# Rebalancing block placement onto GpSimd, moving the last tile's variance onto ScalarE, and splitting the final store

A Trainium2 kernel in raw Bass, reviewed for correctness before it was run.

## The reference

~~~python
import numpy as np
import jax
import jax.numpy as jnp
def _softmax(x, axis=-1):
    return jax.nn.softmax(x, axis=axis)
def _gelu(x):
    return jax.nn.gelu(x, approximate=True)
def _silu(x):
    return jax.nn.silu(x)
def _sigmoid(x):
    return jax.nn.sigmoid(x)
def _layernorm(x, axis=-1, eps=1e-05):
    m = jnp.mean(x, axis=axis, keepdims=True)
    v = jnp.var(x, axis=axis, keepdims=True)
    return (x - m) / jnp.sqrt(v + eps)
def _scatter_add(tgt, idx, src, axis=0):
    return tgt.at[idx].add(src)
def _segment_sum(src, seg, n):
    return jax.ops.segment_sum(src, seg, n)
kernel_name = 'mk_seq_preln_d1_jaxref_r8_221f88'
def setup_inputs(seed: int=0):
    np.random.seed(seed)
    _w = jnp.asarray
    def _L0_attn_setup():
        import jax, jax.numpy as jnp
        import numpy as np
        EPS = 1e-05
        def layernorm(x, g, b):
            m = jnp.mean(x, axis=-1, keepdims=True)
            v = jnp.mean(jnp.square(x - m), axis=-1, keepdims=True)
            return (x - m) * jax.lax.rsqrt(v + EPS) * g + b
        def delta(x, gates_w, gates_b, lr_w, lr_b, out_w, out_b):
            N, T, C = x.shape
            qkv = x @ gates_w + gates_b
            q, k, v = jnp.split(qkv, 3, axis=-1)
            lr = x @ lr_w + lr_b
            k = k / jnp.linalg.norm(k, axis=-1, keepdims=True)
            K = jnp.tril(jnp.einsum('ntc,nsc->nts', k, k), k=-1)
            A = K + jnp.eye(T, dtype=x.dtype)
            u = jax.scipy.linalg.solve_triangular(A, v, lower=True)
            score = jnp.einsum('nsk,ntk->nst', q, k)
            y = jnp.einsum('nst,ntv->nsv', score, lr * u)
            return y @ out_w + out_b
        def mlp(x, w1, b1, w2, b2):
            return jax.nn.relu(x @ w1 + b1) @ w2 + b2
        N, T, C = (8, 256, 128)
        key = jax.random.key(seed)
        ks = jax.random.split(key, 16)
        s = 0.02
        return {'x': jax.random.normal(ks[0], (N, T, C), jnp.float32), 'dn_g': jnp.ones((C,), jnp.float32), 'dn_b': jnp.zeros((C,), jnp.float32), 'gates_w': jax.random.normal(ks[1], (C, 3 * C), jnp.float32) * s, 'gates_b': jnp.zeros((3 * C,), jnp.float32), 'lr_w': jax.random.normal(ks[2], (C, 1), jnp.float32) * s, 'lr_b': jnp.zeros((1,), jnp.float32), 'out_w': jax.random.normal(ks[3], (C, C), jnp.float32) * s, 'out_b': jnp.zeros((C,), jnp.float32), 'mn_g': jnp.ones((C,), jnp.float32), 'mn_b': jnp.zeros((C,), jnp.float32), 'w1': jax.random.normal(ks[4], (C, C), jnp.float32) * s, 'b1': jnp.zeros((C,), jnp.float32), 'w2': jax.random.normal(ks[5], (C, C), jnp.float32) * s, 'b2': jnp.zeros((C,), jnp.float32)}
    _L0_attn_in = _L0_attn_setup()
    def _L0_ffn_setup():
        import jax, jax.numpy as jnp
        import numpy as np
        B, S, H, E = (2, 1024, 128, 8)
        SCALE = 0.5
        key = jax.random.key(seed)
        k1, k2 = jax.random.split(key)
        x = jax.random.normal(k1, (B, S, H), dtype=jnp.float32)
        gate_w = jax.random.normal(k2, (E, H), dtype=jnp.float32) * 0.02
        coeff = SCALE * (1.0 + 0.05 * jnp.arange(E, dtype=jnp.float32))
        expert_w = coeff[:, None, None] * jnp.eye(H, dtype=jnp.float32)
        return {'x': x, 'gate_w': gate_w, 'expert_w': expert_w}
    _L0_ffn_in = _L0_ffn_setup()
    _d = {'L0_attn_x': _L0_attn_in['x'], 'L0_attn_dn_g': _L0_attn_in['dn_g'], 'L0_attn_dn_b': _L0_attn_in['dn_b'], 'L0_attn_gates_w': _L0_attn_in['gates_w'], 'L0_attn_gates_b': _L0_attn_in['gates_b'], 'L0_attn_lr_w': _L0_attn_in['lr_w'], 'L0_attn_lr_b': _L0_attn_in['lr_b'], 'L0_attn_out_w': _L0_attn_in['out_w'], 'L0_attn_out_b': _L0_attn_in['out_b'], 'L0_attn_mn_g': _L0_attn_in['mn_g'], 'L0_attn_mn_b': _L0_attn_in['mn_b'], 'L0_attn_w1': _L0_attn_in['w1'], 'L0_attn_b1': _L0_attn_in['b1'], 'L0_attn_w2': _L0_attn_in['w2'], 'L0_attn_b2': _L0_attn_in['b2'], 'L0_ffn_gate_w': _L0_ffn_in['gate_w'], 'L0_ffn_expert_w': _L0_ffn_in['expert_w']}
    _x0 = _d['L0_attn_x']
    _d['L0_attn_x'] = jax.random.normal(jax.random.fold_in(jax.random.key(seed), 1), (4, 1024, 128), dtype=_x0.dtype)
    del _x0
    return _d
def reference(L0_attn_x, L0_attn_dn_g, L0_attn_dn_b, L0_attn_gates_w, L0_attn_gates_b, L0_attn_lr_w, L0_attn_lr_b, L0_attn_out_w, L0_attn_out_b, L0_attn_mn_g, L0_attn_mn_b, L0_attn_w1, L0_attn_b1, L0_attn_w2, L0_attn_b2, L0_ffn_gate_w, L0_ffn_expert_w):
    def _L0_attn_ref(x, dn_g, dn_b, gates_w, gates_b, lr_w, lr_b, out_w, out_b, mn_g, mn_b, w1, b1, w2, b2):
        import jax, jax.numpy as jnp
        import numpy as np
        EPS = 1e-05
        def layernorm(x, g, b):
            m = jnp.mean(x, axis=-1, keepdims=True)
            v = jnp.mean(jnp.square(x - m), axis=-1, keepdims=True)
            return (x - m) * jax.lax.rsqrt(v + EPS) * g + b
        def delta(x, gates_w, gates_b, lr_w, lr_b, out_w, out_b):
            N, T, C = x.shape
            qkv = x @ gates_w + gates_b
            q, k, v = jnp.split(qkv, 3, axis=-1)
            lr = x @ lr_w + lr_b
            k = k / jnp.linalg.norm(k, axis=-1, keepdims=True)
            K = jnp.tril(jnp.einsum('ntc,nsc->nts', k, k), k=-1)
            A = K + jnp.eye(T, dtype=x.dtype)
            u = jax.scipy.linalg.solve_triangular(A, v, lower=True)
            score = jnp.einsum('nsk,ntk->nst', q, k)
            y = jnp.einsum('nst,ntv->nsv', score, lr * u)
            return y @ out_w + out_b
        def mlp(x, w1, b1, w2, b2):
            return jax.nn.relu(x @ w1 + b1) @ w2 + b2
        x = x + delta(layernorm(x, dn_g, dn_b), gates_w, gates_b, lr_w, lr_b, out_w, out_b)
        x = x + mlp(layernorm(x, mn_g, mn_b), w1, b1, w2, b2)
        return x
    def _L0_ffn_ref(x, gate_w, expert_w):
        import jax, jax.numpy as jnp
        import numpy as np
        B, S, H, E = (2, 1024, 128, 8)
        SCALE = 0.5
        scores = jnp.einsum('bsh,eh->bse', x, gate_w)
        chosen = jnp.argmax(scores, axis=-1)
        onehot = jax.nn.one_hot(chosen, gate_w.shape[0], dtype=x.dtype)
        expert_out = jnp.einsum('bsh,efh->bsef', x, expert_w)
        return x + jnp.einsum('bsef,bse->bsf', expert_out, onehot)
    x = L0_attn_x
    x = x + _L0_attn_ref(_layernorm(x, axis=-1), L0_attn_dn_g, L0_attn_dn_b, L0_attn_gates_w, L0_attn_gates_b, L0_attn_lr_w, L0_attn_lr_b, L0_attn_out_w, L0_attn_out_b, L0_attn_mn_g, L0_attn_mn_b, L0_attn_w1, L0_attn_b1, L0_attn_w2, L0_attn_b2)
    x = x + _L0_ffn_ref(_layernorm(x, axis=-1), L0_ffn_gate_w, L0_ffn_expert_w)
    return x
_drawn_inputs = setup_inputs
def setup_inputs(seed=0):
    import zlib
    import numpy as np
    out = dict(_drawn_inputs(seed))
    spreads = {'L0_attn_dn_g': (1.0, 0.6),
     'L0_attn_dn_b': (0.0, 0.8),
     'L0_attn_gates_b': (0.0, 0.1),
     'L0_attn_out_b': (0.0, 0.1),
     'L0_attn_mn_g': (1.0, 0.6),
     'L0_attn_mn_b': (0.0, 0.8),
     'L0_attn_b1': (0.0, 0.8),
     'L0_attn_b2': (0.0, 0.1)}
    factors = {'L0_attn_w1': 3.55, 'L0_attn_w2': 2.748, 'L0_ffn_gate_w': 3.439}
    for name, (base, spread) in spreads.items():
        noise = np.random.default_rng([zlib.crc32(name.encode()), seed]).standard_normal(out[name].shape)
        drawn = base * np.exp(spread * noise) if base else spread * noise
        out[name] = jnp.asarray(drawn.astype(out[name].dtype))
    for name, factor in factors.items():
        out[name] = (out[name] * factor).astype(out[name].dtype)
    return out
~~~

## The kernel before

This version passed the check below.

Parts that the change does not touch are left out, as marked.

~~~python
from contextlib import ExitStack
import concourse.bass as bass
from concourse import mybir
P = 128
Q = 32
EPS = 1e-5
ALU = mybir.AluOpType
ACT = mybir.ActivationFunctionType
AX_X = mybir.AxisListType.X
AX_XY = mybir.AxisListType.XY
F32 = mybir.dt.float32
I32 = mybir.dt.int32
def delta_block_kernel(
    nc: bass.Bass,
    x: bass.AP, dn_g: bass.AP, dn_b: bass.AP, gates_w: bass.AP, gates_b: bass.AP,
    lr_w: bass.AP, lr_b: bass.AP, out_w: bass.AP, out_b: bass.AP,
    mn_g: bass.AP, mn_b: bass.AP, w1: bass.AP, b1: bass.AP, w2: bass.AP, b2: bass.AP,
    gate_w: bass.AP, expert_w: bass.AP,
    out: bass.AP,
):
    NS, L, C = x.shape
    E, F, _ = expert_w.shape
    T = L // P
    NB = P // Q
    TN = T * NS
    NG = 2
    TG = T // NG
    GN = TG * NS
    VW = C + 1
    EH = E // 2
    KW = Q // 2
    assert C == P and F == P and NS == 4 and TN == Q and E == 8 and GN == KW
    PARTS = ((0, 1), (1, 2), (2, 3), (3, 4), (4, 6), (6, 8))
    PART = [j for j, (lo, hi) in enumerate(PARTS) for _ in range(lo, hi)]
    ALL, LOW, HIGH = (0, 1, 2, 3), (0, 1), (2, 3)
    XH_POOL = [()] + [LOW] * (TG - 1) + [(0, 1, 2)] * TG
    XH_ACT = [LOW] + [(2,)] * (TG - 1) + [()] * TG
    XH_DVE = [HIGH] + [(3,)] * (T - 1)
    x_v = x.rearrange("n (t p) c -> p t n c", p=P)
    out_v = out.rearrange("n (t p) c -> p t n c", p=P)
    with ExitStack() as ctx:
        def sb(name, shape, dtype=F32):
            return ctx.enter_context(nc.sbuf_tensor(name, shape, dtype))
        def sem(name):
            return ctx.enter_context(nc.semaphore(name))
        ps = ctx.enter_context(nc.psum_tensor("ps", [P, 8, 512], F32))
# ... lines 47 to 68 left out
        PLACE = (1, 0) + tuple(range(2, E))
        COLS = [slice(0, E + F)] + [slice(E + e * F, E + min(e + 2, E) * F) for e in range(1, E, 2)]
# ... lines 71 to 76 left out
        gg_all = sb("gg_all", [P, T, NS, P])
        tt_all = sb("tt_all", [P, T, NS, P])
        da_all = sb("da_all", [2 * Q, T, NS, 2 * Q])
        st = sb("st", [P, 3, T, NS, 6])
        mv = sb("mv", [P, 3, T, NS, 2])
        ab, sd = sb("ab", [P, T, 2, NS]), sb("sd", [P, T, 2, NS])
        rr, nb = sb("rr", [P, T, 2, NS]), sb("nb", [P, T, 2, NS])
        sd2, rr2 = sb("sd2", [P, 2, T, NS]), sb("rr2", [P, 2, T, NS])
        nb2 = sb("nb2", [P, T, NS])
        gd = [sb(f"gd{g}", [P, GN, Q]) for g in range(NG)]
        lt, lts = sb("lt", [P, Q, Q]), sb("lts", [P, Q, Q])
        xi = [sb(f"xi{g}", [P, Q, KW]) for g in range(NG)]
        prod = sb("prod", [P, 2, Q * KW // 4 + Q])
        rd = sb("rd", [P, Q])
        nkl = [sb(f"nkl{g}", [P, Q]) for g in range(NG)]
        nk = [sb(f"nk{g}", [P, Q]) for g in range(NG)]
        d_all = [sb(f"d_all{g}", [P, GN, Q]) for g in range(NG)]
        dT_all = [sb(f"dT_all{g}", [P, GN, Q]) for g in range(NG)]
        yT = [sb(f"yT{s}", [P, NS, Q]) for s in range(2)]
# ... lines 96 to 127 left out
        gd_sent = [sem(f"gd_sent{g}") for g in range(NG)]
        gd_copied, gd_act, gd_pool = sem("gd_copied"), sem("gd_act"), sem("gd_pool")
        lt_done, rd_done, nkl_done, elim = sem("lt_done"), sem("rd_done"), sem("nkl_done"), sem("elim")
        dT_done, d_done, nk_done = sem("dT_done"), sem("d_done"), sem("nk_done")
        odd_sent, zero_sent, two_sent, rest_sent = [[sem(f"{name}_sent{g}") for g in range(NG)]
                                                    for name in ("odd", "zero", "two", "rest")]
        wq_mm, wq_ready, gate_mm, gate_ready = sem("wq_mm"), sem("wq_ready"), sem("gate_mm"), sem("gate_ready")
        ewT_mm, ewT_ready, ewC_mm, ewC_ready, ewC_done = (sem("ewT_mm"), sem("ewT_ready"), sem("ewC_mm"), sem("ewC_ready"),
                                                          sem("ewC_done"))
        tt_act = sem("tt_act")
        ya_mm, yb_mm, za_mm, zb_mm, y64_mm, t12_mm = (sem("ya_mm"), sem("yb_mm"), sem("za_mm"), sem("zb_mm"),
                                                      sem("y64_mm"), sem("t12_mm"))
        ya_ready, za_ready, y64_ready = sem("ya_ready"), sem("za_ready"), sem("y64_ready")
        yb_ready, zb_ready, t12_ready = [[sem(f"{name}_ready{g}") for g in range(2)] for name in ("yb", "zb", "t12")]
        ks_mm, rv_ready, w_mm, w_ready, lrw_ready = (sem("ks_mm"), sem("rv_ready"), sem("w_mm"), sem("w_ready"),
                                                     sem("lrw_ready"))
        s_mm, s_ready, m_mm = sem("s_mm"), sem("s_ready"), sem("m_mm")
        h_dve, h_pool, xb2_ready = sem("h_dve"), sem("h_pool"), sem("xb2_ready")
        lrw_last, mm_ready, mw_mm, gn_mm = sem("lrw_last"), sem("mm_ready"), sem("mw_mm"), sem("gn_mm")
        mw_ready, gn_ready = [[sem(f"{name}_ready{pair}") for pair in range(2)] for name in ("mw", "gn")]
        dl_mm, h2_ready, xb_ready = sem("dl_mm"), sem("h2_ready"), sem("xb_ready")
        hst_done, hmv_done, hsd_done, hrr_done, hnb_done = (sem("hst_done"), sem("hmv_done"), sem("hsd_done"),
                                                            sem("hrr_done"), sem("hnb_done"))
        tn_ready, tT_mm, tT_ready = sem("tn_ready"), sem("tT_mm"), sem("tT_ready")
        hid_mm, hid_ready, out_mm, x1_ready = sem("hid_mm"), sem("hid_ready"), sem("out_mm"), sem("x1_ready")
        x1T_mm, x1T_ready, max_done, mask_ready = (sem("x1T_mm"), sem("x1T_ready"), sem("max_done"),
                                                   sem("mask_ready"))
        xst_done, xmv_done, xsd_done, xrr_done = sem("xst_done"), sem("xmv_done"), sem("xsd_done"), sem("xrr_done")
        ex_mm, picked, default_set, scaled, added, last_added, stored = (
            sem("ex_mm"), sem("picked"), sem("default_set"), sem("scaled"), sem("added"), sem("last_added"), sem("stored"))
        def parts(j):
            m, w = Q - 1 - j, j // 2 + 1
            top = m if m * w < Q else (m + 1) // 2
            return [(half, lo, hi) for half, lo, hi in ((0, j + 1, j + 1 + top), (1, j + 1 + top, Q)) if hi > lo]
        ELIM = 4 + sum(2 * len(parts(j)) for j in range(Q - 1))
        def part(j):
            w = COLS[j].stop - COLS[j].start
# ... lines 165 to 168 left out
        block = ctx.enter_context(nc.Block())
        def earlier(eng, semaphore, value):
            if value > 0:
                eng.wait_ge(semaphore, value)
        def joined(eng, pair, t):
            if t > TG:
# ... lines 175 to 181 left out
        def upto(t, of):
            return NS * t + of[-1] + 1
        def by_block(t, g, r, b, lo=0, hi=TG):
            return t[r, TG * g + lo:TG * g + hi, :, Q * b:Q * b + Q].rearrange("p t n c -> p (t n) c")
        def both(n):
            return ps[:, 4 + n // 2, 2 * C * (n % 2):2 * C * (n % 2) + 2 * C]
        @block.sync
        def _(sp):
            sp.dma_start(x_all[:, 0, 0:2], x_v[:, 0, 0:2]).then_inc(x_loaded[0], 16)
            sp.dma_start(x_all[:, 0, 2:4], x_v[:, 0, 2:4]).then_inc(x_half, 16)
            ew_v = expert_w.rearrange("e f h -> f e h")
            for t in range(1, T):
                sp.dma_start(x_all[:, t], x_v[:, t]).then_inc(x_loaded[t], 16)
                if t < 3:
                    e = slice(E - EH * t, E - EH * (t - 1))
                    sp.dma_start(ew[:, e, :], ew_v[:, e, :]).then_inc(ew_loaded[t - 1], 16)
            for dst, src in ((wall[:, 0:C], gates_w[:, 0:C]), (wall[:, 2 * C:3 * C], gates_w[:, 2 * C:3 * C]),
                             (wall[:, 3 * C:3 * C + 1], lr_w), (ball[:, 0:3 * C], gates_b.unsqueeze(0)),
                             (ball[:, 3 * C:3 * C + 1], lr_b.unsqueeze(0))):
                sp.dma_start(dst, src).then_inc(v_loaded, 16)
            sp.dma_start(gw[:, :], gate_w).then_inc(e_loaded, 16)
            for dst, src in ((wo[:, :], out_w), (w1s[:, :], w1), (w2s[:, :], w2), (bob[:, :], out_b.partition_broadcast(P)),
                             (b2s[:, :], b2.partition_broadcast(P)), (vec[1][0:1, :], mn_g.unsqueeze(0)),
                             (vec[1][1:2, :], mn_b.unsqueeze(0)), (vec[1][2:3, :], b1.unsqueeze(0))):
                sp.dma_start(dst, src).then_inc(w_loaded, 16)
            for t in range(T):
                if t in (TG - 2, TG - 1):
                    continue
                sp.wait_ge(g_ready, t + 1)
                for b in range(NB):
                    r = slice(Q * b, Q * b + Q)
                    sp.dma_start(gd[t // TG][r, t % TG * NS:t % TG * NS + NS, :],
                                 gg_all[r, t, :, Q * b:Q * b + Q]).then_inc(gd_sent[t // TG], 16)
            sp.wait_ge(tt_clear, 2)
            for g in range(NG):
                def turned(b, lo):
                    r = slice(Q * b, Q * b + Q)
                    return by_block(tt_all, g, r, b, lo), dT_all[g][r, lo * NS:GN]
                def plain(b, lo):
                    r = slice(Q * b, Q * b + Q)
                    return by_block(da_all, g, r, b, lo), d_all[g][r, lo * NS:GN]
                sp.wait_ge(d_done, g + 1)
                dst, src = plain(1, 0)
                sp.dma_start(dst, src).then_inc(rest_sent[g], 16)
                sp.wait_ge(dT_done, g + 1)
                for (dst, src), sent in ((turned(2, 0), two_sent), (turned(1, 1), odd_sent), (turned(3, 1), odd_sent),
                                         (turned(0, 0), rest_sent), (plain(0, 1), zero_sent)):
                    sp.dma_start(dst, src).then_inc(sent[g], 16)
            for t in range(T - 1):
                sp.wait_ge(added, t + 1)
                sp.dma_start(out_v[:, t], x_all[:, t]).then_inc(stored, 16)
            for half, ready, value in ((0, added, T), (1, last_added, 1)):
                sp.wait_ge(ready, value)
                n = slice(2 * half, 2 * half + 2)
                sp.dma_start(out_v[:, T - 1, n], x_all[:, T - 1, n]).then_inc(stored, 16)
            sp.wait_ge(stored, 16 * (T + 1))
        @block.gpsimd
        def _(pool):
            nc.gpsimd.memset(ident[:], 0.0).then_inc(zeroed, 1)
            nc.gpsimd.memset(cent[:], 1.0 / C).then_inc(zeroed, 1)
            nc.gpsimd.memset(onec[:], 1.0)
            nc.gpsimd.memset(epsc[:], EPS).then_inc(consts_ready, 1)
            pool.wait_ge(zeroed, 1)
            nc.gpsimd.affine_select(out=ident[:], in_=ident[:], compare_op=ALU.not_equal, fill=1.0, base=0,
                                    pattern=[[-1, P]], channel_multiplier=1).then_inc(ident_ready, 1)
            pool.wait_ge(ident_ready, 1)
            pool.wait_ge(zeroed, 2)
            nc.gpsimd.tensor_tensor(cent[:], ident[:], cent[:], ALU.subtract).then_inc(cent_ready, 1)
            for t in range(3, T):
                last = nc.gpsimd.memset(tt_all[:, t], 0.0)
            last.then_inc(tt_clear, 1)
            pool.wait_ge(xh_dve, len(XH_DVE[0]))
            for g in range(NG):
                nc.gpsimd.memset(xi[g][:], 0.0).then_inc(xi_ready, 1)
            for t in range(1, T):
                pool.wait_ge(rr_done, PART[t] + 1)
                for n in XH_POOL[t]:
                    nc.gpsimd.tensor_scalar(xh[:, t, n], x_all[:, t, n], mv[:, 0, t, n, 0:1], rr[:, t, 1, n:n + 1],
                                            ALU.subtract, ALU.mult).then_inc(xh_pool, 1)
                if t == TG:
                    pool.wait_ge(g_ready, TG - 1)
                    pool.wait_ge(xh_pool, sum(len(XH_POOL[i]) for i in range(t + 1)))
                    for b in LOW:
                        r = slice(Q * b, Q * b + Q)
                        nc.gpsimd.tensor_copy(gd[0][r, (TG - 2) * NS:(TG - 1) * NS, :],
                                              gg_all[r, TG - 2, :, Q * b:Q * b + Q]).then_inc(gd_pool, 1)
                    pool.wait_ge(gd_pool, len(LOW))
            nc.gpsimd.memset(da_all[0:Q, :, :, Q:2 * Q].rearrange("p t n c -> p (t n) c"), 0.0).then_inc(da_clear, 1)
            pool.wait_ge(dT_done, NG)
            pool.wait_ge(w_loaded, 16 * 8)
            nc.gpsimd.tensor_scalar(bob[:], bob[:], 1.0 / C, None, ALU.mult).then_inc(bo_ready, 1)
            for q in range(2):
                lo = E + EH * F * q
                pool.wait_ge(ewC_ready, q + 1)
                w = ewC[:, lo:lo + EH * F].rearrange("p (e f) -> p e f", e=EH)
                nc.gpsimd.tensor_tensor(w, w, cent[:, :].unsqueeze(1).broadcast_to([P, EH, F]), ALU.add).then_inc(ewC_done, 1)
            pool.wait_ge(xT_mm, T)
            pool.wait_ge(first_rr, 1)
            for t in range(T):
                for n in LOW:
# ... lines 282 to 284 left out
            def xb2_(t):
                pool.wait_ge(h_pool, t + 1)
                pool.wait_ge(h_dve, t + 1)
                nc.gpsimd.tensor_tensor(x_all[:, t], x_all[:, t], b2s[:, :].unsqueeze(1).broadcast_to([P, NS, C]),
                                        ALU.add).then_inc(xb2_ready, 1)
            def xb_(t, of=ALL):
                pool.wait_ge(h2_ready, upto(t, of))
                pool.wait_ge(xb2_ready, t + 1)
                nc.gpsimd.tensor_tensor(x_all[:, t, span(of)], x_all[:, t, span(of)], h_all[:, t, span(of)],
                                        ALU.add).then_inc(xb_ready, len(of))
            def add_(t):
                pool.wait_ge(scaled, t + 1)
                n = span(LOW if t == T - 1 else ALL)
                nc.gpsimd.tensor_tensor(x_all[:, t, n], x_all[:, t, n], sel[t % 2][:, n], ALU.add).then_inc(added, 1)
            pool.wait_ge(h_dve, 4)
            xb2_(0)
            xb2_(1)
            pool.wait_ge(h_dve, 6)
            xb2_(2)
            xb2_(3)
            pool.wait_ge(hnb_done, 2)
            xb_(0, LOW)
            pool.wait_ge(hnb_done, NS)
            xb_(0, HIGH)
            xb_(1)
# ... lines 310 to 318 left out
        def _(act):
# ... lines 320 to 323 left out
            def root(j):
                lo, hi = PARTS[j]
                act.wait_ge(ab_done, j + 1)
                nc.scalar.activation(sd[:, lo:hi, 1], ab[:, lo:hi, 1], ACT.Sqrt).then_inc(sd_done, 1)
            def xh_(t):
                act.wait_ge(nb_done, PART[t] + 1)
                for n in XH_ACT[t]:
                    nc.scalar.activation(xh[:, t, n], x_all[:, t, n], ACT.Identity, bias=nb[:, t, 1, n:n + 1],
                                         scale=rr[:, t, 1, n:n + 1]).then_inc(xh_act, 1)
            def xnT_(t):
                act.wait_ge(xT_mm, t + 1)
                nc.scalar.activation(rows(xnT_all[:, t]), ps[:, 0, :], ACT.Identity, bias=onec[:, 0:1]).then_inc(xnT_ready, 1)
            def kT_(t):
                act.wait_ge(kT_mm, t + 1)
                nc.scalar.activation(rows(kT_all[:, t]), ps[:, 1, :], ACT.Identity, bias=kb).then_inc(kT_ready, 1)
            def k_(t):
                act.wait_ge(k_mm, t + 1)
# ... lines 341 to 361 left out
            def nkl_(g):
                act.wait_ge(lt_done, g + 1)
                nc.scalar.activation(nkl[g][:], diagonal(lt), ACT.Sqrt).then_inc(nkl_done, 1)
            root(0)
            xh_(0)
# ... lines 367 to 412 left out
            def ewC_(q):
                act.wait_ge(ewC_mm, q + 1)
                lo = E + EH * F * q
                nc.scalar.copy(ewC[:, lo:lo + EH * F], ps[:, 6 + q, :]).then_inc(ewC_ready, 1)
            def plain_place(g):
                act.wait_ge(d_done, g + 1)
                nc.scalar.copy(by_block(da_all, g, slice(0, Q), 0, 0, 1), d_all[g][0:Q, 0:NS]).then_inc(tt_act, 1)
            def odd_place(g):
                act.wait_ge(dT_done, g + 1)
                act.wait_ge(tt_clear, 2)
                for b in (1, 3):
                    r = slice(Q * b, Q * b + Q)
                    last = nc.scalar.copy(by_block(tt_all, g, r, b, 0, 1), dT_all[g][r, 0:NS])
                last.then_inc(tt_act, 1)
            def ya(t):
                act.wait_ge(ya_mm, t + 1)
                nc.scalar.copy(yT[t % 2][0:Q].rearrange("p n c -> p (n c)"), ps[0:Q, 6, 0:NS * Q]).then_inc(ya_ready, 1)
            def yb(t):
                act.wait_ge(yb_mm, t + 1)
                nc.scalar.copy(yT[t % 2][2 * Q:3 * Q].rearrange("p n c -> p (n c)"),
# ... lines 433 to 451 left out
            def rv0(n):
                act.wait_ge(nk_done, 1)
                act.wait_ge(v_ready, 1)
                nc.scalar.mul(rv[:, n], v_all[:, 0, n, 0:C], nk[0][:, n:n + 1]).then_inc(rv_ready, 1)
            ewT_(0)
            ewT_(1)
# ... lines 458 to 462 left out
            k_(4)
            v_(2)
            for n in range(NS):
                rv0(n)
            k_(5)
            v_(3)
            ewC_(1)
            k_(6)
            v_(4)
            plain_place(0)
            odd_place(0)
            ya(0)
            yb(0)
            k_(7)
            zb(0)
            za(0)
            v_(5)
            y64_(0)
            ya(1)
            yb(1)
            act.wait_ge(first_ab, 1)
            nc.scalar.activation(sd[:, :, 0], ab[:, :, 0], ACT.Sqrt).then_inc(first_sd, 1)
            t12(0)
            v_(6)
# ... lines 487 to 549 left out
                act.wait_ge(m_mm, pair + 1)
                nc.scalar.copy(mm[:, span(of)], ps[:, 4 + pair, :].rearrange("p (n c) -> p n c", n=2)[:, :, C:2 * C]
                               ).then_inc(mm_ready, 1)
            act.wait_ge(mw_mm, 1)
            nc.scalar.copy(mw[:, 0:2], tiles(6)[:, 0:2]).then_inc(mw_ready[0], 1)
            def hroot(t, of=ALL):
                act.wait_ge(hmv_done, upto(t, of))
                nc.scalar.activation(sd2[:, 0, t, span(of)], mv[:, 1, t, span(of), 1], ACT.Sqrt,
                                     bias=epsc[:, 0:1]).then_inc(hsd_done, len(of))
            def xroot(t):
                act.wait_ge(xmv_done, t + 1)
                nc.scalar.activation(sd2[:, 1, t], mv[:, 2, t, :, 1], ACT.Sqrt, bias=epsc[:, 0:1]).then_inc(xsd_done, 1)
            def tn_(t, of):
                act.wait_ge(hnb_done, upto(t, of))
                earlier(act, tT_mm, NS * (t - 1))
                for n in of:
                    nc.scalar.activation(tn[t % 2][:, n], h_all[:, t, n], ACT.Identity, bias=nb2[:, t, n:n + 1],
                                         scale=rr2[:, 0, t, n:n + 1]).then_inc(tn_ready, 1)
            def tT_(t, of=ALL, bank=1):
                act.wait_ge(tT_mm, upto(t, of))
                earlier(act, hid_mm, NS * (t - 1))
                nc.scalar.activation(rows(tT[t % 2][:, span(of)]), rows(tiles(bank)[:, span(of)]), ACT.Identity, bias=mnb,
                                     scale=mng).then_inc(tT_ready, len(of))
            def hid_(t, of=ALL, bank=2):
                act.wait_ge(hid_mm, upto(t, of))
                earlier(act, out_mm, NS * (t - 1))
                nc.scalar.activation(rows(hid[t % 2][:, span(of)]), rows(tiles(bank)[:, span(of)]), ACT.Relu,
                                     bias=b1c).then_inc(hid_ready, len(of))
            def x1T_(t, of=ALL, bank=1):
                act.wait_ge(x1T_mm, upto(t, of))
                nc.scalar.copy(rows(x1T[t % 2][:, span(of)]), rows(tiles(bank)[:, span(of)])).then_inc(x1T_ready, len(of))
            def default(t, pair):
                i = 2 * t + pair
                act.wait_ge(ex_mm, len(COLS) * i + 2)
                earlier(act, added, t - 1)
                nc.scalar.copy(sel[t % 2][:, 2 * pair:2 * pair + 2], expert(0)).then_inc(default_set, 1)
            def scale(t, of=ALL):
                act.wait_ge(picked, (E - 1) * (2 * t + of[-1] // 2 + 1))
                act.wait_ge(xrr_done, t + 1)
# ... lines 589 to 600 left out
            hid_(0, HIGH, 7)
            tn_(1, LOW)
            x1T_(0, LOW)
            tn_(1, HIGH)
            x1T_(0, HIGH, 6)
            tT_(1)
            for t in range(T):
                if 0 < t < T - 1:
                    tT_(t + 1)
                xroot(t)
                if t == 0:
                    hroot(2)
                default(t, 0)
                if 0 < t < T - 2:
                    hroot(t + 2)
                if t + 1 < T:
                    hid_(t + 1)
                if t + 2 < T:
                    tn_(t + 2, ALL)
                if t > 0:
                    scale(t - 1)
                default(t, 1)
                if t + 1 < T:
                    x1T_(t + 1)
            scale(T - 1, LOW)
        @block.vector
        def _(dve):
            nc.vector.memset(oner[:], 1.0 / C).then_inc(row_ready, 1)
            for t in range(3):
                last = nc.vector.memset(tt_all[:, t], 0.0)
            last.then_inc(tt_clear, 1)
            dve.wait_ge(ident_ready, 1)
            nc.vector.tensor_reduce(pm[:], ident[:, :].rearrange("p (b q t) -> p q b t", b=NB, q=2), AX_XY,
                                    ALU.add).then_inc(pm_ready, 1)
            def stats(t):
                dve.wait_ge(x_loaded[t], 16)
# ... lines 637 to 641 left out
            def aggr(j):
# ... lines 643 to 649 left out
                nc.vector.tensor_scalar(ab[:, lo:hi, 1], mv[:, 0, lo:hi, :, 1], 1.0 + EPS, EPS * EPS, ALU.mult,
                                        ALU.add).then_inc(ab_done, 1)
            def scales(j):
                lo, hi = PARTS[j]
                dve.wait_ge(sd_done, j + 1)
                nc.vector.reciprocal(rr[:, lo:hi, 1], sd[:, lo:hi, 1]).then_inc(rr_done, 1)
                if lo < TG:
                    dve.wait_ge(rr_done, j + 1)
                    nc.vector.scalar_tensor_tensor(nb[:, lo:hi, 1], mv[:, 0, lo:hi, :, 0], -1.0, rr[:, lo:hi, 1],
                                                   ALU.mult, ALU.mult).then_inc(nb_done, 1)
            def xh_(t):
                dve.wait_ge(rr_done, PART[t] + 1)
                for n in XH_DVE[t]:
                    nc.vector.tensor_scalar(xh[:, t, n], x_all[:, t, n], mv[:, 0, t, n, 0:1], rr[:, t, 1, n:n + 1],
                                            ALU.subtract, ALU.mult).then_inc(xh_dve, 1)
            stats(0)
            aggr(0)
# ... lines 667 to 677 left out
            dve.wait_ge(kb_mm, 1)
            nc.vector.tensor_tensor(kb, ps[:, 5, 0:1], bkc, ALU.add).then_inc(kb_ready, 1)
            aggr(2)
            stats(3)
# ... lines 682 to 689 left out
            dve.wait_ge(v_loaded, 16 * 5)
            nc.vector.tensor_scalar(bmean[:], dnb.broadcast_to([P, P]), 1.0 / C, None, ALU.mult).then_inc(scaled_w, 1)
            for of in (slice(0, C), slice(2 * C, 3 * C + 1)):
                nc.vector.tensor_scalar(gall[:, of], wall[:, of], dng, None, ALU.mult).then_inc(scaled_w, 1)
            scales(4)
            xh_(4)
# ... lines 696 to 710 left out
            def prepare(g):
# ... lines 712 to 725 left out
                for lo, hi in ((0, 12), (12, Q - 1)):
                    nc.vector.tensor_tensor(lts[:, lo:hi, lo + 1:Q], lt[:, lo:hi, lo + 1:Q],
                                            rd[:, lo + 1:Q].unsqueeze(1).broadcast_to([P, hi - lo, Q - 1 - lo]),
                                            ALU.mult).then_inc(elim, 1)
                dve.wait_ge(xi_ready, g + 1)
                dve.wait_ge(pm_ready, 1)
                flat = xi[g][:, :, :].rearrange("p r k -> p (r k)")
                for q in range(2):
                    nc.vector.tensor_scalar(flat[:, KW * q:KW * q + (KW - 1) * (2 * KW + 1) + 1:2 * KW + 1], rd[:, q:Q:2],
                                            pm[:, q:q + 1], None, ALU.mult).then_inc(elim, 1)
            def eliminate(g, start, stop):
                done = ELIM * g + 4 + sum(2 * len(parts(j)) for j in range(start))
# ... lines 738 to 831 left out
            for n in HIGH:
                dve.wait_ge(w_mm, t * NS + n + 1)
                nc.vector.tensor_scalar(ww[t % 2][:, n, C:2 * C], ps[:, n, C:2 * C], v_all[:, t, n, C:VW], None,
                                        ALU.mult).then_inc(lrw_last, 1)
            h_(T - 2)
            h_(T - 1)
# ... lines 838 to 840 left out
            for pair, (bank, of) in enumerate(((7, LOW), (3, HIGH))):
                dve.wait_ge(gn_mm, pair + 1)
                nc.vector.tensor_tensor(gn[:, span(of)], tiles(bank)[:, span(of)],
                                        bob[:, :].unsqueeze(1).broadcast_to([P, 2, C]), ALU.add).then_inc(gn_ready[pair], 1)
            def h2_(t, of=ALL, bank=0):
                dve.wait_ge(dl_mm, upto(t, of))
                dve.wait_ge(h_pool, t + 1)
                dve.wait_ge(h_dve, t + 1)
                nc.vector.tensor_tensor(h_all[:, t, span(of)], tiles(bank)[:, span(of)], h_all[:, t, span(of)],
                                        ALU.add).then_inc(h2_ready, len(of))
            def hstats(t, of=ALL):
                dve.wait_ge(h2_ready, upto(t, of))
# ... lines 853 to 860 left out
            def hscale(t, of=ALL):
                dve.wait_ge(hsd_done, upto(t, of))
                nc.vector.reciprocal(rr2[:, 0, t, span(of)], sd2[:, 0, t, span(of)]).then_inc(hrr_done, len(of))
            def hbias(t, of=ALL):
                dve.wait_ge(hrr_done, upto(t, of))
                nc.vector.scalar_tensor_tensor(nb2[:, t, span(of)], mv[:, 1, t, span(of), 0], -1.0, rr2[:, 0, t, span(of)],
                                               ALU.mult, ALU.mult).then_inc(hnb_done, len(of))
            def x1_(t, of=ALL, bank=2):
                dve.wait_ge(out_mm, upto(t, of))
                dve.wait_ge(xb_ready, upto(t, of))
                nc.vector.tensor_tensor(x_all[:, t, span(of)], tiles(bank)[:, span(of)], x_all[:, t, span(of)],
                                        ALU.add).then_inc(x1_ready, len(of))
            def xstats(t, of):
                dve.wait_ge(x1_ready, upto(t, of))
                for n in of:
                    last = nc.vector.bn_stats(st[:, 2, t, n], x_all[:, t, n])
                last.then_inc(xst_done, len(of))
            def xaggr(t):
# ... lines 879 to 881 left out
                last.then_inc(xmv_done, 1)
            def xscale(t):
                dve.wait_ge(xsd_done, t + 1)
                nc.vector.reciprocal(rr2[:, 1, t], sd2[:, 1, t]).then_inc(xrr_done, 1)
            def choose(t, pair):
                i = 2 * t + pair
# ... lines 888 to 933 left out
            for t in range(T):
                nxt, ahead, far = t + 1 < T, t + 2 < T, t + 3 < T
                if ahead:
                    hscale(t + 2)
                choose(t, 0)
                if ahead:
                    hbias(t + 2)
                pick(t, 0, 0)
                pick(t, 0, 1)
                pick(t, 0, 2)
                if t == 1:
                    h2_(T - 1)
                xscale(t)
                pick(t, 0, 3)
                pick(t, 0, 4)
                pick(t, 0, 5)
                if nxt:
                    x1_(t + 1)
                pick(t, 0, 6)
                choose(t, 1)
                pick(t, 1, 0)
                if nxt:
                    xstats(t + 1, LOW)
                pick(t, 1, 1)
                if nxt:
                    xstats(t + 1, HIGH)
                pick(t, 1, 2)
                if nxt:
                    xaggr(t + 1)
                pick(t, 1, 3)
                pick(t, 1, 4)
                pick(t, 1, 5)
                pick(t, 1, 6)
                if far:
                    hstats(t + 3)
                    haggr(t + 3)
            t = T - 1
            dve.wait_ge(xrr_done, T)
            dve.wait_ge(picked, 2 * (E - 1) * T)
            for n in HIGH:
                last = nc.vector.scalar_tensor_tensor(x_all[:, t, n], sel[t % 2][:, n], rr2[:, 1, t, n:n + 1], x_all[:, t, n],
                                                      ALU.mult, ALU.add)
            last.then_inc(last_added, 1)
        @block.tensor
        def _(pe):
            def turn(bank, src, ready, of=ALL, by=1):
                for n in of:
                    last = nc.tensor.transpose(tiles(bank)[:, n], src(n), ident[:])
                last.then_inc(ready, by)
            def four(bank, lhsT, rhs, ready, of=ALL, by=1):
                for n in of:
                    last = nc.tensor.matmul(tiles(bank)[:, n], lhsT(n), rhs(n), start=True, stop=True)
                last.then_inc(ready, by)
            def xT_(t):
                for of, done in ((XH_ACT, xh_act), (XH_DVE, xh_dve), (XH_POOL, xh_pool)):
# ... lines 989 to 1003 left out
            def v_(t, of=ALL):
# ... lines 1005 to 1009 left out
                if NS - 1 in of:
                    last.then_inc(v_mm, 1)
            def folded(dst, of, ready):
                nc.tensor.matmul(dst, cent[:], gall[:, of], start=True, stop=False)
                nc.tensor.matmul(dst, bmean[:], wall[:, of], start=False, stop=False)
                nc.tensor.matmul(dst, oner[:], ball[:, of], start=False, stop=True).then_inc(ready, 1)
            def unread(count):
                for _ in range(count):
                    nc.tensor.matmul(ps[:, 7, 0:P], ident[:], ident[:], start=True, stop=True)
            def columns(j, at, ready):
                nc.tensor.transpose(ps[:, 5, at:at + 3], vec[j][:], ident[0:3, 0:3]).then_inc(ready, 1)
            def ewT_(q):
                pe.wait_ge(ew_loaded[q], 16)
# ... lines 1023 to 1032 left out
            def gate_():
                pe.wait_ge(wq_ready, 1)
                pe.wait_ge(last_cols, 1)
                nc.tensor.matmul(ps[:, 5, 328:328 + E], cent[:], gwT[:], start=True, stop=True).then_inc(gate_mm, 1)
            def ewC_(q):
                pe.wait_ge(ewT_ready, q + 1)
                nc.tensor.matmul(ps[:, 6 + q, :], cent[:], ewT[:, EH * q:EH * q + EH, :].rearrange("p e f -> p (e f)"),
                                 start=True, stop=True).then_inc(ewC_mm, 1)
            def ya(t):
                if t % TG == 0:
                    pe.wait_ge(tt_act, 2 * (t // TG) + 2)
                else:
                    pe.wait_ge(odd_sent[t // TG], 16 * 2)
                earlier(pe, za_ready, t)
                joined(pe, zb_ready, t)
                for n in range(NS):
                    for bank, lo, ready in ((6, 0, ya_mm), (7, 2 * Q, yb_mm)):
                        hi = lo + Q
                        last = nc.tensor.matmul(ps[lo:lo + Q, bank, n * Q:n * Q + Q], gg_all[hi:hi + Q, t, n, lo:lo + Q],
                                                tt_all[hi:hi + Q, t, n, hi:hi + Q], start=True, stop=True)
                        if n == NS - 1:
                            last.then_inc(ready, 1)
            def za(t):
                s = t % 2
                if t % TG == 0:
                    pe.wait_ge(tt_act, 2 * (t // TG) + 2)
                else:
                    pe.wait_ge(zero_sent[t // TG], 16)
                pe.wait_ge(ya_ready, t + 1)
                joined(pe, yb_ready, t + 1)
                for n in range(NS):
                    lower = nc.tensor.matmul(ps[2 * Q:3 * Q, 7, (NS + n) * Q:(NS + n + 1) * Q],
                                             d_all[t // TG][2 * Q:3 * Q, t % TG * NS + n], yT[s][2 * Q:3 * Q, n],
                                             start=True, stop=True)
                    if n == NS - 1:
# ... lines 1068 to 1150 left out
            def w_(t, n):
                pe.wait_ge(rv_ready, t * NS + n + 1)
                if n == 0:
                    joined(pe, t12_ready, t + 1)
                nc.tensor.matmul(ps[:, n, C:2 * C], tt_all[:, t, n], rv[:, n], start=True, stop=True).then_inc(w_mm, 1)
            def s_(t, n, of=slice(0, 2 * C)):
                if of.stop == C:
                    pe.wait_ge(w_ready, t * NS + n + 1)
# ... lines 1159 to 1168 left out
            FIRST, SECOND = slice(0, C), slice(C, 2 * C)
# ... lines 1170 to 1275 left out
_INS = ["x", "dn_g", "dn_b", "gates_w", "gates_b", "lr_w", "lr_b", "out_w", "out_b", "mn_g", "mn_b", "w1", "b1", "w2", "b2"]
def kernel(**inputs):
# ... lines 1278 to 1283 left out
    for name in [f"L0_attn_{n}" for n in _INS] + ["L0_ffn_gate_w", "L0_ffn_expert_w"]:
        a = _np.ascontiguousarray(inputs[name])
        arrays[f"in_{name}_dram"] = a
        args.append(nc.dram_tensor(f"in_{name}_dram", a.shape, _mybir.dt.from_np(a.dtype), kind="ExternalInput").ap())
    shape = inputs["L0_attn_x"].shape
    args.append(nc.dram_tensor("out_dram", shape, _mybir.dt.float32, kind="ExternalOutput").ap())
# ... lines 1290 to 1293 left out
~~~

## The change

The change takes work off the critical engines at two points. For the first group, two of the three small block placements that ScalarE made before `ya(0)` go to GpSimd under a new semaphore, `tt_pool`. For the last row tile, ScalarE replaces VectorE's `bn_stats`/`bn_aggr` with two accumulating passes, the negated mean and then the sum of squared deviations, so VectorE can go on picking experts. The final high-half store is split per sequence, so the first DMA can leave while the second sequence is still being added.

~~~diff
--- before.py
+++ after.py
@@ -82,8 +82,10 @@
         ab, sd = sb("ab", [P, T, 2, NS]), sb("sd", [P, T, 2, NS])
         rr, nb = sb("rr", [P, T, 2, NS]), sb("nb", [P, T, 2, NS])
         sd2, rr2 = sb("sd2", [P, 2, T, NS]), sb("rr2", [P, 2, T, NS])
         nb2 = sb("nb2", [P, T, NS])
+        ACT_STATS = range(T - 1, T)
+        xm, xv = sb("xm", [P, T, NS]), sb("xv", [P, T, NS])
         gd = [sb(f"gd{g}", [P, GN, Q]) for g in range(NG)]
         lt, lts = sb("lt", [P, Q, Q]), sb("lts", [P, Q, Q])
         xi = [sb(f"xi{g}", [P, Q, KW]) for g in range(NG)]
         prod = sb("prod", [P, 2, Q * KW // 4 + Q])
@@ -133,9 +135,9 @@
                                                     for name in ("odd", "zero", "two", "rest")]
         wq_mm, wq_ready, gate_mm, gate_ready = sem("wq_mm"), sem("wq_ready"), sem("gate_mm"), sem("gate_ready")
         ewT_mm, ewT_ready, ewC_mm, ewC_ready, ewC_done = (sem("ewT_mm"), sem("ewT_ready"), sem("ewC_mm"), sem("ewC_ready"),
                                                           sem("ewC_done"))
-        tt_act = sem("tt_act")
+        tt_act, tt_pool = sem("tt_act"), sem("tt_pool")
         ya_mm, yb_mm, za_mm, zb_mm, y64_mm, t12_mm = (sem("ya_mm"), sem("yb_mm"), sem("za_mm"), sem("zb_mm"),
                                                       sem("y64_mm"), sem("t12_mm"))
         ya_ready, za_ready, y64_ready = sem("ya_ready"), sem("za_ready"), sem("y64_ready")
         yb_ready, zb_ready, t12_ready = [[sem(f"{name}_ready{g}") for g in range(2)] for name in ("yb", "zb", "t12")]
@@ -151,8 +153,9 @@
         tn_ready, tT_mm, tT_ready = sem("tn_ready"), sem("tT_mm"), sem("tT_ready")
         hid_mm, hid_ready, out_mm, x1_ready = sem("hid_mm"), sem("hid_ready"), sem("out_mm"), sem("x1_ready")
         x1T_mm, x1T_ready, max_done, mask_ready = (sem("x1T_mm"), sem("x1T_ready"), sem("max_done"),
                                                    sem("mask_ready"))
+        xsum_done, xsq_done = sem("xsum_done"), sem("xsq_done")
         xst_done, xmv_done, xsd_done, xrr_done = sem("xst_done"), sem("xmv_done"), sem("xsd_done"), sem("xrr_done")
         ex_mm, picked, default_set, scaled, added, last_added, stored = (
             sem("ex_mm"), sem("picked"), sem("default_set"), sem("scaled"), sem("added"), sem("last_added"), sem("stored"))
         def parts(j):
@@ -229,13 +232,14 @@
                     sp.dma_start(dst, src).then_inc(sent[g], 16)
             for t in range(T - 1):
                 sp.wait_ge(added, t + 1)
                 sp.dma_start(out_v[:, t], x_all[:, t]).then_inc(stored, 16)
-            for half, ready, value in ((0, added, T), (1, last_added, 1)):
-                sp.wait_ge(ready, value)
-                n = slice(2 * half, 2 * half + 2)
+            sp.wait_ge(added, T)
+            sp.dma_start(out_v[:, T - 1, 0:2], x_all[:, T - 1, 0:2]).then_inc(stored, 16)
+            for n in HIGH:
+                sp.wait_ge(last_added, n - 1)
                 sp.dma_start(out_v[:, T - 1, n], x_all[:, T - 1, n]).then_inc(stored, 16)
-            sp.wait_ge(stored, 16 * (T + 1))
+            sp.wait_ge(stored, 16 * (T + 2))
         @block.gpsimd
         def _(pool):
             nc.gpsimd.memset(ident[:], 0.0).then_inc(zeroed, 1)
             nc.gpsimd.memset(cent[:], 1.0 / C).then_inc(zeroed, 1)
@@ -266,8 +270,13 @@
                         nc.gpsimd.tensor_copy(gd[0][r, (TG - 2) * NS:(TG - 1) * NS, :],
                                               gg_all[r, TG - 2, :, Q * b:Q * b + Q]).then_inc(gd_pool, 1)
                     pool.wait_ge(gd_pool, len(LOW))
             nc.gpsimd.memset(da_all[0:Q, :, :, Q:2 * Q].rearrange("p t n c -> p (t n) c"), 0.0).then_inc(da_clear, 1)
+            pool.wait_ge(d_done, 1)
+            nc.gpsimd.tensor_copy(by_block(da_all, 0, slice(0, Q), 0, 0, 1), d_all[0][0:Q, 0:NS]).then_inc(tt_pool, 1)
+            pool.wait_ge(dT_done, 1)
+            pool.wait_ge(tt_clear, 2)
+            nc.gpsimd.tensor_copy(by_block(tt_all, 0, slice(3 * Q, P), 3, 0, 1), dT_all[0][3 * Q:P, 0:NS]).then_inc(tt_pool, 1)
             pool.wait_ge(dT_done, NG)
             pool.wait_ge(w_loaded, 16 * 8)
             nc.gpsimd.tensor_scalar(bob[:], bob[:], 1.0 / C, None, ALU.mult).then_inc(bo_ready, 1)
             for q in range(2):
@@ -419,9 +428,9 @@
                 nc.scalar.copy(by_block(da_all, g, slice(0, Q), 0, 0, 1), d_all[g][0:Q, 0:NS]).then_inc(tt_act, 1)
             def odd_place(g):
                 act.wait_ge(dT_done, g + 1)
                 act.wait_ge(tt_clear, 2)
-                for b in (1, 3):
+                for b in (1, 3)[:g + 1]:
                     r = slice(Q * b, Q * b + Q)
                     last = nc.scalar.copy(by_block(tt_all, g, r, b, 0, 1), dT_all[g][r, 0:NS])
                 last.then_inc(tt_act, 1)
             def ya(t):
@@ -468,9 +477,8 @@
             v_(3)
             ewC_(1)
             k_(6)
             v_(4)
-            plain_place(0)
             odd_place(0)
             ya(0)
             yb(0)
             k_(7)
@@ -555,9 +563,24 @@
             def hroot(t, of=ALL):
                 act.wait_ge(hmv_done, upto(t, of))
                 nc.scalar.activation(sd2[:, 0, t, span(of)], mv[:, 1, t, span(of), 1], ACT.Sqrt,
                                      bias=epsc[:, 0:1]).then_inc(hsd_done, len(of))
+            def xsum(t):
+                act.wait_ge(x1_ready, NS * (t + 1))
+                for n in range(NS):
+                    last = nc.scalar.activation(rv[:, n], x_all[:, t, n], ACT.Identity, scale=-1.0 / C, accum_out=xm[:, t, n:n + 1])
+                last.then_inc(xsum_done, 1)
+            def xsq(t):
+                act.wait_ge(xsum_done, t - ACT_STATS[0] + 1)
+                for n in range(NS):
+                    last = nc.scalar.activation(rv[:, n], x_all[:, t, n], ACT.Square, bias=xm[:, t, n:n + 1],
+                                                accum_out=xv[:, t, n:n + 1])
+                last.then_inc(xsq_done, 1)
             def xroot(t):
+                if t in ACT_STATS:
+                    act.wait_ge(xsq_done, t - ACT_STATS[0] + 1)
+                    nc.scalar.activation(sd2[:, 1, t], xv[:, t], ACT.Sqrt, bias=epsc[:, 0:1], scale=1.0 / C).then_inc(xsd_done, 1)
+                    return
                 act.wait_ge(xmv_done, t + 1)
                 nc.scalar.activation(sd2[:, 1, t], mv[:, 2, t, :, 1], ACT.Sqrt, bias=epsc[:, 0:1]).then_inc(xsd_done, 1)
             def tn_(t, of):
                 act.wait_ge(hnb_done, upto(t, of))
@@ -606,12 +629,16 @@
             tT_(1)
             for t in range(T):
                 if 0 < t < T - 1:
                     tT_(t + 1)
-                xroot(t)
+                if t < T - 1:
+                    xroot(t)
                 if t == 0:
                     hroot(2)
                 default(t, 0)
+                if t == T - 1:
+                    xsq(t)
+                    xroot(t)
                 if 0 < t < T - 2:
                     hroot(t + 2)
                 if t + 1 < T:
                     hid_(t + 1)
@@ -621,8 +648,10 @@
                     scale(t - 1)
                 default(t, 1)
                 if t + 1 < T:
                     x1T_(t + 1)
+                if t + 1 == T - 1:
+                    xsum(t + 1)
             scale(T - 1, LOW)
         @block.vector
         def _(dve):
             nc.vector.memset(oner[:], 1.0 / C).then_inc(row_ready, 1)
@@ -942,24 +971,27 @@
                 pick(t, 0, 1)
                 pick(t, 0, 2)
                 if t == 1:
                     h2_(T - 1)
-                xscale(t)
+                if nxt:
+                    xscale(t)
                 pick(t, 0, 3)
                 pick(t, 0, 4)
                 pick(t, 0, 5)
+                if not nxt:
+                    xscale(t)
                 if nxt:
                     x1_(t + 1)
                 pick(t, 0, 6)
                 choose(t, 1)
                 pick(t, 1, 0)
-                if nxt:
+                if ahead:
                     xstats(t + 1, LOW)
                 pick(t, 1, 1)
-                if nxt:
+                if ahead:
                     xstats(t + 1, HIGH)
                 pick(t, 1, 2)
-                if nxt:
+                if ahead:
                     xaggr(t + 1)
                 pick(t, 1, 3)
                 pick(t, 1, 4)
                 pick(t, 1, 5)
@@ -970,11 +1002,10 @@
             t = T - 1
             dve.wait_ge(xrr_done, T)
             dve.wait_ge(picked, 2 * (E - 1) * T)
             for n in HIGH:
-                last = nc.vector.scalar_tensor_tensor(x_all[:, t, n], sel[t % 2][:, n], rr2[:, 1, t, n:n + 1], x_all[:, t, n],
-                                                      ALU.mult, ALU.add)
-            last.then_inc(last_added, 1)
+                nc.vector.scalar_tensor_tensor(x_all[:, t, n], sel[t % 2][:, n], rr2[:, 1, t, n:n + 1], x_all[:, t, n],
+                                               ALU.mult, ALU.add).then_inc(last_added, 1)
         @block.tensor
         def _(pe):
             def turn(bank, src, ready, of=ALL, by=1):
                 for n in of:
@@ -1038,10 +1069,13 @@
                 pe.wait_ge(ewT_ready, q + 1)
                 nc.tensor.matmul(ps[:, 6 + q, :], cent[:], ewT[:, EH * q:EH * q + EH, :].rearrange("p e f -> p (e f)"),
                                  start=True, stop=True).then_inc(ewC_mm, 1)
             def ya(t):
-                if t % TG == 0:
-                    pe.wait_ge(tt_act, 2 * (t // TG) + 2)
+                if t == 0:
+                    pe.wait_ge(tt_act, 1)
+                    pe.wait_ge(tt_pool, 2)
+                elif t == TG:
+                    pe.wait_ge(tt_act, 3)
                 else:
                     pe.wait_ge(odd_sent[t // TG], 16 * 2)
                 earlier(pe, za_ready, t)
                 joined(pe, zb_ready, t)
@@ -1053,10 +1087,13 @@
                         if n == NS - 1:
                             last.then_inc(ready, 1)
             def za(t):
                 s = t % 2
-                if t % TG == 0:
-                    pe.wait_ge(tt_act, 2 * (t // TG) + 2)
+                if t == 0:
+                    pe.wait_ge(tt_act, 1)
+                    pe.wait_ge(tt_pool, 2)
+                elif t == TG:
+                    pe.wait_ge(tt_act, 3)
                 else:
                     pe.wait_ge(zero_sent[t // TG], 16)
                 pe.wait_ge(ya_ready, t + 1)
                 joined(pe, yb_ready, t + 1)
~~~

## The check

The check is the build for the chip, then a run in the instruction-level simulator with its race detector on. The run must end, and the outputs must be finite and agree with the reference within bounds. The ways it can end:

A. it passes
B. a data race: two accesses to the same memory (SBUF, PSUM or DRAM) that nothing orders, a PSUM bank conflict among them
C. a semaphore race: a wait that different increments can meet, or an increment or clear that is not ordered with a wait and can change what the wait sees
D. deadlock or hang: instructions wait on each other for ever, whether the build finds the cycle, the simulator stops, or the run times out
E. NaN or inf turns up in an output or on the way
F. wrong values: finite, but they differ from the reference by more than the check allows
G. a read of memory that was never written or still holds another tile's data, or an access out of bounds
H. the build refuses the kernel: no space, an operand or instruction that the hardware rules do not allow, or a check of the builder such as low-precision accumulation
I. the chip stops the program with an error

## The review, before the run

Constants: T = 8, NS = 4, TG = 4, NG = 2, and `ACT_STATS = range(7, 8)`.

**Block placement counts.**
- `odd_place(0)` now iterates `(1, 3)[:1]`, which is block 1. `odd_place(1)` still does both blocks.
- `plain_place(0)` is gone, so `tt_act` reaches 1 after group 0 and 3 after `plain_place(1)` and `odd_place(1)`. PE waits for 1 and 3.
- `tt_pool` gets exactly two increments, both from GpSimd, and PE waits for 2 in `ya(0)` and `za(0)`.
- A stale `tt_act` wait for 4 in the unshown PE lines would hang. PE runs in order, though, so `y64`/`t12` need no such wait of their own.

**Placement ordering.**
- GpSimd waits `d_done` 1 before reading `d_all[0]`, and `dT_done` 1 with `tt_clear` 2 before writing `tt_all[96:128, 0]`. These are the conditions ScalarE had.
- `tt_clear` 2 covers VectorE's clear of t = 0..2.
- The `da_all` clear covers columns Q:2Q and the copy covers 0:Q, so the bytes are disjoint.
- The DMAs `turned(3, 1)` and `plain(0, 1)` start at t = 1, so they do not overlap the copies.
- PE's read of `d_all[0]` in `za(0)` was ordered through ScalarE's `d_done` wait. It is now ordered through GpSimd's wait and `tt_pool`.
- GpSimd formerly stopped at `dT_done` 2 at this same point. Stopping earlier at 1 adds no cycle, and nothing it owes to group 0 elimination comes later.
- GpSimd touches only SBUF here, with source and destination starting on the same partition.

**Last-tile statistics.**
- `xsum(7)` waits `x1_ready` 32. The `x1_` increments total 8 × 4 = 32, and `x1T_(7)` just before it already implies them.
- `xsq(7)` waits `xsum_done` 1, which orders the `xm` bias read and the second write of `rv`. `xroot(7)` waits `xsq_done` 1 before reading `xv`.
- Only the last of four activations increments. ScalarE is strict FIFO, and the passing code already uses this idiom.
- `xm` and `xv` are fully written at t = 7 and not read elsewhere in the visible code.

**Dump buffer `rv`.** Its last real reader is PE's `w_(7, n)`. That precedes `out_mm` for tile 7 in PE order, which leads to `x1_ready` and then ScalarE. The reuse is ordered, unless an unshown alias exists.

**Overwriting x.** `add_(7)` needs `scaled` 8, which ScalarE issues after `xsq`. VectorE's final update follows `xscale(7)`, which waits `xsd_done` 8, also after `xsq`. Neither can overtake the reads.

**Dropped VectorE stats.** `xaggr` now covers tiles 0..6, so `xmv_done` reaches 7. `xroot(6)` needs 7, and `xroot(7)` no longer uses it. `xsd_done` and `xrr_done` still reach 8.

**Deadlock in trip 7.** ScalarE runs `default(7, 0)`, `xsq`, `xroot`, `scale(6)`, `default(7, 1)`. VectorE runs six picks and then `xscale(7)`. `default(7, 0)` needs the early expert matmuls and `added` 6, neither of which depends on `xscale(7)`. `scale(6)` needs `picked` 98 and `xrr_done` 7, both from trip 6. There is no cycle.

**Numerics.** Identity with scale −1/C accumulates −mean. Square with that bias accumulates Σ(x−mean)². Sqrt with scale 1/C and bias EPS gives √(var+ε). The Trainium skill's activation-table page gives the accumulator as an fp32 sum along the free dimension, applied after scale and bias. Centred squares avoid cancellation. The mean itself is not needed later, since `cent` is folded into the gate and expert weights.

**Stores.** 7 + 1 + 2 = 10 DMAs, and the final wait is 16 × 10. `last_added` waits are 1 and 2, matched by two ordered VectorE increments.

**Resources.** The new cost is 256 bytes per partition and three semaphores. Neither total is visible, so a small build risk stays.

The least trusted place is the ScalarE `accum_out` path with `rv` as dump, followed by any unseen `tt_act` wait. Nothing visible breaks either.

A 86%, B 4%, C 1%, D 3%, E 1%, F 2%, G 1%, H 2%, I 0%

Forecast: A

## The result

The version failed with a data race.

~~~text
RaceCondition: Serialization hazard (Pool instruction with Q7 core 6 reading SBUF partitions 96-111 then Pool instruction with Q7 core 0 reading SBUF partitions 96-111): the earlier instruction is Pool instruction #38 and engine Pool is only synchronized with Pool instructions through #32 when the current instruction issues; two Q7 cores both reading, or both writing, the same 16 SBUF partitions at the same time can corrupt data and hang the Pool engine (seen on trn2 hardware). Make the Pool engine wait for the earlier instruction's completion before it issues the current one.
Earlier instruction:
I-195 :  PL TensorScalarPtr out=[dt.float32@h_all_set+3840:[[4096, 128], [1, 128]]] in=[dt.float32@x_all_set+3840:[[4096, 128], [1, 128]], dt.float32@mv_set+60:[[192, 128], [1, 1]], dt.float32@rr_set+62:[[64, 128], [1, 1]]] op0=AluOpType.subtract reverse0=False op1=AluOpType.mult reverse1=False apply_transpose=False is_tensor_scalar_addr=False is_scalar_tensor_tensor=False is_tensor_tensor_scan=False negate_second_output=False  update:S[xh_pool]++1
Current instruction:
I-201 :  PL TensorCopy wait:S[tt_clear]>=2 out=[dt.float32@tt_all_set+393312:[[4096, 32], [128, 4], [1, 32]]] in=[dt.float32@dT_all0_set+49152:[[512, 32], [1, 128]]]  update:S[tt_pool]++1
~~~

## The repair

A later version passed the same check. Against the failing version:

~~~diff
--- before.py
+++ after.py
@@ -265,23 +265,25 @@
                 if t == TG:
                     pool.wait_ge(g_ready, TG - 1)
                     pool.wait_ge(xh_pool, sum(len(XH_POOL[i]) for i in range(t + 1)))
                     for b in LOW:
                         r = slice(Q * b, Q * b + Q)
                         nc.gpsimd.tensor_copy(gd[0][r, (TG - 2) * NS:(TG - 1) * NS, :],
                                               gg_all[r, TG - 2, :, Q * b:Q * b + Q]).then_inc(gd_pool, 1)
                     pool.wait_ge(gd_pool, len(LOW))
             nc.gpsimd.memset(da_all[0:Q, :, :, Q:2 * Q].rearrange("p t n c -> p (t n) c"), 0.0).then_inc(da_clear, 1)
+            pool.wait_ge(xh_pool, sum(len(of) for of in XH_POOL))
             pool.wait_ge(d_done, 1)
             nc.gpsimd.tensor_copy(by_block(da_all, 0, slice(0, Q), 0, 0, 1), d_all[0][0:Q, 0:NS]).then_inc(tt_pool, 1)
             pool.wait_ge(dT_done, 1)
             pool.wait_ge(tt_clear, 2)
             nc.gpsimd.tensor_copy(by_block(tt_all, 0, slice(3 * Q, P), 3, 0, 1), dT_all[0][3 * Q:P, 0:NS]).then_inc(tt_pool, 1)
+            pool.wait_ge(tt_pool, 2)
             pool.wait_ge(dT_done, NG)
             pool.wait_ge(w_loaded, 16 * 8)
             nc.gpsimd.tensor_scalar(bob[:], bob[:], 1.0 / C, None, ALU.mult).then_inc(bo_ready, 1)
             for q in range(2):
                 lo = E + EH * F * q
                 pool.wait_ge(ewC_ready, q + 1)
                 w = ewC[:, lo:lo + EH * F].rearrange("p (e f) -> p e f", e=EH)
                 nc.gpsimd.tensor_tensor(w, w, cent[:, :].unsqueeze(1).broadcast_to([P, EH, F]), ALU.add).then_inc(ewC_done, 1)
             pool.wait_ge(xT_mm, T)
~~~

## Which parts matter

Each of these was run through the same check:

- only the part of the repair at lines 274 to 274 (from `pool.wait_ge(d_done, 1)`) of the failing version: passed the check
- only the part of the repair at lines 279 to 279 (from `pool.wait_ge(dT_done, NG)`) of the failing version: failed with a data race, as before

## Why

The fault is in the second block placement that moved to GpSimd: `nc.gpsimd.tensor_copy(by_block(tt_all, 0, slice(3 * Q, P), 3, 0, 1), dT_all[0][3 * Q:P, 0:NS])`. It runs on 32 partitions starting at 96. Nothing makes the Pool engine wait for its own latest 128-partition scaling first.

The offsets in the message identify both instructions.
- **Earlier.** The `mv` row holds 192 elements, and 60 = 7·8 + 2·2. The `rr` offset is 62 = 7·8 + 4 + 2. The output offset is 3840 = (7·4 + 2)·128. This is the `xh` scaling for t = 7, n = 2, the last in `XH_POOL`. Its handle prints as `h_all_set`.
- **Current.** 393312 = 96·4096 + 96 is partition 96, column 96 of `tt_all`. 49152 = 96·512 is partition 96 of `dT_all0`.

The two instructions share no bytes. What the message reports is partitions 96-111, read by a different Q7 core in each. In the 128-partition scaling, core 6 reads those partitions. In the 32-partition copy, the tool says core 0 reads them. Core 0 can finish its share of the scaling, go on to the copy, and read 96-111 while core 6 is still reading there.

The waits before the copy, `d_done`, `dT_done` and `tt_clear`, order the data it uses. With these and all earlier waits, Pool's knowledge of its own completions reaches only through #32, and the scaling is #38. If consecutive numbers here are consecutive engine instructions, #33 to #38 are the six scalings of t = 6 and t = 7.

The other moved copy, on partitions 0-31, was not reported. A consistent reading is that cores 0 and 1 serve those partitions in both instructions, so each core keeps its own order. The message does not state this.

The version before the change had no such pair at this point. ScalarE made these copies, and Pool's next instruction after the `da_all` memset covered all 128 partitions.

The deciding repair line is `pool.wait_ge(xh_pool, sum(len(of) for of in XH_POOL))`. The sum is 0 + 3·2 + 4·3 = 18, which is every `xh_pool` increment, so Pool holds until #38 and all scalings before it are complete. That is what the message asks for. It orders the cores for real, so for the reported pair it is a cure and not a way of silencing the check. Alone, with the wait at line 279 left out, it passed.

`pool.wait_ge(tt_pool, 2)` comes after both copies, so it cannot order anything ahead of them. Alone it failed with the same race. It guards the other direction: a later 128-partition instruction, such as the `bob` scaling, starting while core 0 still works on 96-111. The check passed without it. Whether another wait already ordered that pair, or the checker found nothing to object to, is not settled.

The ScalarE variance, the `last_added` split and the `tt_act` counts have no part in the fault, because the passing version keeps them unchanged. The evidence also does not settle whether the two instructions would overlap in time.

## On a chip

By the tool message, two Q7 cores reading the same 16 partitions at once can corrupt data and hang the Pool engine, seen on trn2 hardware, so this is more than a checker's objection. The Trainium skill's "GPSIMD Engine Reference" supports part of the mechanism, since a core starts the next Pool instruction when its own share is done. Its measured harm is a stale read and not two readers, and it gives core k partitions 16k to 16k+15 of every instruction, so core 0 on partition 96 rests on the tool message alone. Whether this kernel's timing would bring the two together on a chip was not run.

## The review in hindsight

The review forecast A and gave B 4%. The gap lies at "GpSimd touches only SBUF here, with source and destination starting on the same partition" and "These are the conditions ScalarE had." Neither statement is shown false, but the review stopped there. It checked the copy's data and its operand rules. It assumed that Pool's program order covers everything else, so waits that were enough on ScalarE would be enough on GpSimd.

GpSimd is eight cores, and the Trainium skill's "GPSIMD Engine Reference" warns that consecutive Pool instructions are not a barrier between them. The review never asked which Pool instructions might still be running when the copy issues.

The code showed the needed discipline a few lines earlier. The partial-partition `gd[0]` copies are preceded by `pool.wait_ge(xh_pool, sum(len(XH_POOL[i]) for i in range(t + 1)))` and followed by `pool.wait_ge(gd_pool, len(LOW))`. The new copies have neither, and the scalings of t = 5, 6 and 7 lie in between with no wait on `xh_pool`. That core 0 serves partition 96 in a 32-partition copy could not be read from the code, and the skill's mapping says otherwise, but the contrast was enough to raise B.

The least trusted place was put on `accum_out` and on unseen `tt_act` waits, and neither failed. The counts of `tt_act`, `tt_pool`, `last_added` and `stored` were right.

## What to carry to other kernels

When work moves to GpSimd, do not carry over only the waits that its old engine had. If the moved instruction covers part of the partitions, above all if it starts above 0, find the last Pool instruction whose completion Pool has waited for and list the Pool instructions after it that touch the same partitions, even in other tensors and even if both only read. Where a different Q7 core in each of the two both reads, or both writes, the same 16 partitions, check that a wait or an explicit drain covers the completion of the earlier one before the moved instruction issues, and check the Pool instructions that follow it against it in the same way. A guarded copy of the same kind elsewhere in the kernel is a strong hint that an unguarded one needs the same waits.
